# PSUM layout and issue order of the per-edge term products in the relational and pair passes: the tensor-engine producer, the vector-engine weighting, and the view they share

A Trainium2 kernel in raw Bass, reviewed for correctness before it was run.

## The reference

~~~python
import numpy as np
import jax
import jax.numpy as jnp
def _softmax(x, axis=-1):
    return jax.nn.softmax(x, axis=axis)
def _gelu(x):
    return jax.nn.gelu(x, approximate=True)
def _silu(x):
    return jax.nn.silu(x)
def _sigmoid(x):
    return jax.nn.sigmoid(x)
def _layernorm(x, axis=-1, eps=1e-05):
    m = jnp.mean(x, axis=axis, keepdims=True)
    v = jnp.var(x, axis=axis, keepdims=True)
    return (x - m) / jnp.sqrt(v + eps)
def _scatter_add(tgt, idx, src, axis=0):
    return tgt.at[idx].add(src)
def _segment_sum(src, seg, n):
    return jax.ops.segment_sum(src, seg, n)
kernel_name = 'mk_gnn_resnorm_d4_gnn_r64_986ae4'
def setup_inputs(seed: int=0):
    np.random.seed(seed)
    _w = jnp.asarray
    def _rec_inputs():
        import jax
        import jax.numpy as jnp
        _gk = jax.random.key(seed)
        x = -0.0005121 + 1.001 * jax.random.normal(jax.random.fold_in(_gk, 1), (100000, 64), jnp.float32)
        src = jax.random.randint(jax.random.fold_in(_gk, 2), (50000,), 0, 100000, jnp.int32)
        dst = jnp.minimum((100000 * jax.random.uniform(jax.random.fold_in(_gk, 3), (50000,)) ** 2.0).astype(jnp.int32), 99999)
        _o = jnp.argsort(dst, stable=True)
        src = src[_o]
        dst = dst[_o]
        edge_attr_8 = -0.000153872 + 1.00011 * jax.random.normal(jax.random.fold_in(_gk, 12), (50000, 8), jnp.float32)
        edge_type_8 = jax.random.randint(jax.random.fold_in(_gk, 13), (50000,), 0, 8, jnp.int32)
        edge_weight = 0.000937891 + 0.999965 * jax.random.normal(jax.random.fold_in(_gk, 14), (50000,), jnp.float32)
        return (x, src, dst, edge_attr_8, edge_type_8, edge_weight)
    x, src, dst, edge_attr_8, edge_type_8, edge_weight = _rec_inputs()
    def _L0_gnn_setup():
        import jax, jax.numpy as jnp
        import numpy as np
        N_NODES = 50000
        N_EDGES = 12500
        D_IN = 64
        D_H0 = 64
        D_H1 = 64
        N_RELS = 8
        N_BASES = 4
        def _rel_graph_conv(h, src, dst, etype, basis, coeff, loop_w, bias):
            W = jnp.einsum('rb,bio->rio', coeff, basis)
            XW = jnp.einsum('ni,rio->rno', h, W)
            m = XW[etype, src]
            agg = jax.ops.segment_sum(m, dst, num_segments=h.shape[0])
            return agg + h @ loop_w + bias
        key = jax.random.key(seed)
        ks = jax.random.split(key, 12)
        return {'x': jax.random.normal(ks[0], (N_NODES, D_IN), dtype=jnp.float32), 'src': jax.random.randint(ks[1], (N_EDGES,), 0, N_NODES, dtype=jnp.int64), 'dst': jax.random.randint(ks[2], (N_EDGES,), 0, N_NODES, dtype=jnp.int64), 'etype': jax.random.randint(ks[3], (N_EDGES,), 0, N_RELS, dtype=jnp.int64), 'basis1': jax.random.normal(ks[4], (N_BASES, D_IN, D_H0), dtype=jnp.float32) * 0.05, 'coeff1': jax.random.normal(ks[5], (N_RELS, N_BASES), dtype=jnp.float32), 'loop_w1': jax.random.normal(ks[6], (D_IN, D_H0), dtype=jnp.float32) * 0.05, 'bias1': jnp.zeros((D_H0,), dtype=jnp.float32), 'basis2': jax.random.normal(ks[7], (N_BASES, D_H0, D_H1), dtype=jnp.float32) * 0.05, 'coeff2': jax.random.normal(ks[8], (N_RELS, N_BASES), dtype=jnp.float32), 'loop_w2': jax.random.normal(ks[9], (D_H0, D_H1), dtype=jnp.float32) * 0.05, 'bias2': jnp.zeros((D_H1,), dtype=jnp.float32)}
    _L0_gnn_all = _L0_gnn_setup()
    _L0_gnn_in = {k: v for k, v in _L0_gnn_all.items() if k in ('basis1', 'coeff1', 'loop_w1', 'bias1', 'basis2', 'coeff2', 'loop_w2', 'bias2')}
    del _L0_gnn_all
    def _L1_gnn_setup():
        import jax, jax.numpy as jnp
        import numpy as np
        N_NODES = 20000
        N_EDGES = 15625
        C = 64
        H = 64
        N_BASIS = 8
        key = jax.random.key(seed)
        ks = jax.random.split(key, 10)
        def glorot(k, shape):
            fan_in, fan_out = (shape[0], shape[1])
            lim = np.sqrt(6.0 / (fan_in + fan_out)).astype(np.float32)
            return jax.random.uniform(k, shape, jnp.float32, -lim, lim)
        return {'p': jax.random.normal(ks[0], (N_NODES, C), jnp.float32), 'idx_i': jax.random.randint(ks[1], (N_EDGES,), 0, N_NODES), 'idx_j': jax.random.randint(ks[2], (N_EDGES,), 0, N_NODES), 'basis': jax.random.normal(ks[3], (N_EDGES, N_BASIS), jnp.float32), 'pp_W': glorot(ks[4], (C, C)), 'pp_b': jnp.zeros((C,), jnp.float32), 'pi_W1': glorot(ks[5], (2 * C, H)), 'pi_b1': jnp.zeros((H,), jnp.float32), 'pi_W2': glorot(ks[6], (H, H * N_BASIS)), 'ii_W': glorot(ks[7], (H, C)), 'ii_b': jnp.zeros((C,), jnp.float32)}
    _L1_gnn_all = _L1_gnn_setup()
    _L1_gnn_in = {k: v for k, v in _L1_gnn_all.items() if k in ('pp_W', 'pp_b', 'pi_W1', 'pi_b1', 'pi_W2', 'ii_W', 'ii_b')}
    del _L1_gnn_all
    def _L2_gnn_setup():
        import jax, jax.numpy as jnp
        import numpy as np
        N_NODES = 50000
        N_EDGES = 12500
        D = 64
        def _gnn_layer(nf, traj, src, dst, We, be, Wn, bn):
            ef = jnp.concatenate([nf[src], nf[dst], traj[:, None]], axis=-1)
            msg = jax.nn.leaky_relu(ef @ We.T + be, negative_slope=0.01)
            red = jax.ops.segment_sum(msg, dst, num_segments=nf.shape[0])
            h = jnp.concatenate([nf, red], axis=-1)
            return jax.nn.leaky_relu(h @ Wn.T + bn, negative_slope=0.01)
        key = jax.random.key(seed)
        ks = jax.random.split(key, 20)
        inp = {'nf': jax.random.normal(ks[0], (N_NODES, D), dtype=jnp.float32), 'traj': jax.random.normal(ks[1], (N_EDGES,), dtype=jnp.float32), 'src': jax.random.randint(ks[2], (N_EDGES,), 0, N_NODES), 'dst': jax.random.randint(ks[3], (N_EDGES,), 0, N_NODES)}
        s = 0.05
        for l in range(3):
            inp[f'We{l}'] = jax.random.normal(ks[4 + 4 * l], (D, 2 * D + 1), dtype=jnp.float32) * s
            inp[f'be{l}'] = jax.random.normal(ks[5 + 4 * l], (D,), dtype=jnp.float32) * s
            inp[f'Wn{l}'] = jax.random.normal(ks[6 + 4 * l], (D, 2 * D), dtype=jnp.float32) * s
            inp[f'bn{l}'] = jax.random.normal(ks[7 + 4 * l], (D,), dtype=jnp.float32) * s
        return inp
    _L2_gnn_all = _L2_gnn_setup()
    _L2_gnn_in = {k: v for k, v in _L2_gnn_all.items() if k in ('We0', 'be0', 'Wn0', 'bn0', 'We1', 'be1', 'Wn1', 'bn1', 'We2', 'be2', 'Wn2', 'bn2')}
    del _L2_gnn_all
    def _L3_gnn_setup():
        import jax, jax.numpy as jnp
        import numpy as np
        N_NODES = 100000
        N_EDGES = 50000
        N_RELS = 8
        F_IN = 64
        F_OUT = 64
        key = jax.random.key(seed)
        k1, k2, k3, k4, k5, k6 = jax.random.split(key, 6)
        X = jax.random.normal(k1, (N_NODES, F_IN), dtype=jnp.float32)
        W = jax.random.normal(k2, (N_RELS, F_IN, F_OUT), dtype=jnp.float32) * 0.1
        A = jax.random.uniform(k3, (N_EDGES,), dtype=jnp.float32)
        src = jax.random.randint(k4, (N_EDGES,), 0, N_NODES, dtype=jnp.int32)
        dst = jax.random.randint(k5, (N_EDGES,), 0, N_NODES, dtype=jnp.int32)
        etype = jax.random.randint(k6, (N_EDGES,), 0, N_RELS, dtype=jnp.int32)
        return {'X': X, 'W': W, 'A': A, 'src': src, 'dst': dst, 'etype': etype}
    _L3_gnn_all = _L3_gnn_setup()
    _L3_gnn_in = {k: v for k, v in _L3_gnn_all.items() if k in ('W',)}
    del _L3_gnn_all
    return {'x': x, 'src': src, 'dst': dst, 'edge_attr_8': edge_attr_8, 'edge_type_8': edge_type_8, 'edge_weight': edge_weight, 'L0_gnn_basis1': _L0_gnn_in['basis1'], 'L0_gnn_coeff1': _L0_gnn_in['coeff1'], 'L0_gnn_loop_w1': _L0_gnn_in['loop_w1'], 'L0_gnn_bias1': _L0_gnn_in['bias1'], 'L0_gnn_basis2': _L0_gnn_in['basis2'], 'L0_gnn_coeff2': _L0_gnn_in['coeff2'], 'L0_gnn_loop_w2': _L0_gnn_in['loop_w2'], 'L0_gnn_bias2': _L0_gnn_in['bias2'], 'L1_gnn_pp_W': _L1_gnn_in['pp_W'], 'L1_gnn_pp_b': _L1_gnn_in['pp_b'], 'L1_gnn_pi_W1': _L1_gnn_in['pi_W1'], 'L1_gnn_pi_b1': _L1_gnn_in['pi_b1'], 'L1_gnn_pi_W2': _L1_gnn_in['pi_W2'], 'L1_gnn_ii_W': _L1_gnn_in['ii_W'], 'L1_gnn_ii_b': _L1_gnn_in['ii_b'], 'L2_gnn_We0': _L2_gnn_in['We0'], 'L2_gnn_be0': _L2_gnn_in['be0'], 'L2_gnn_Wn0': _L2_gnn_in['Wn0'], 'L2_gnn_bn0': _L2_gnn_in['bn0'], 'L2_gnn_We1': _L2_gnn_in['We1'], 'L2_gnn_be1': _L2_gnn_in['be1'], 'L2_gnn_Wn1': _L2_gnn_in['Wn1'], 'L2_gnn_bn1': _L2_gnn_in['bn1'], 'L2_gnn_We2': _L2_gnn_in['We2'], 'L2_gnn_be2': _L2_gnn_in['be2'], 'L2_gnn_Wn2': _L2_gnn_in['Wn2'], 'L2_gnn_bn2': _L2_gnn_in['bn2'], 'L3_gnn_W': _L3_gnn_in['W']}
def reference(x, src, dst, edge_attr_8, edge_type_8, edge_weight, L0_gnn_basis1, L0_gnn_coeff1, L0_gnn_loop_w1, L0_gnn_bias1, L0_gnn_basis2, L0_gnn_coeff2, L0_gnn_loop_w2, L0_gnn_bias2, L1_gnn_pp_W, L1_gnn_pp_b, L1_gnn_pi_W1, L1_gnn_pi_b1, L1_gnn_pi_W2, L1_gnn_ii_W, L1_gnn_ii_b, L2_gnn_We0, L2_gnn_be0, L2_gnn_Wn0, L2_gnn_bn0, L2_gnn_We1, L2_gnn_be1, L2_gnn_Wn1, L2_gnn_bn1, L2_gnn_We2, L2_gnn_be2, L2_gnn_Wn2, L2_gnn_bn2, L3_gnn_W):
    import jax
    import jax.numpy as jnp
    def _L0_gnn_ref(x, src, dst, etype, basis1, coeff1, loop_w1, bias1, basis2, coeff2, loop_w2, bias2):
        import jax, jax.numpy as jnp
        import numpy as np
        N_NODES = 50000
        N_EDGES = 12500
        D_IN = 64
        D_H0 = 64
        D_H1 = 64
        N_RELS = 8
        N_BASES = 4
        def _rel_graph_conv(h, src, dst, etype, basis, coeff, loop_w, bias):
            W = jnp.einsum('rb,bio->rio', coeff, basis)
            XW = jnp.einsum('ni,rio->rno', h, W)
            m = XW[etype, src]
            agg = jax.ops.segment_sum(m, dst, num_segments=h.shape[0])
            return agg + h @ loop_w + bias
        h = _rel_graph_conv(x, src, dst, etype, basis1, coeff1, loop_w1, bias1)
        h = jax.nn.leaky_relu(h)
        h = _rel_graph_conv(h, src, dst, etype, basis2, coeff2, loop_w2, bias2)
        return h
    def _L1_gnn_ref(p, idx_i, idx_j, basis, pp_W, pp_b, pi_W1, pi_b1, pi_W2, ii_W, ii_b):
        import jax, jax.numpy as jnp
        import numpy as np
        N_NODES = 20000
        N_EDGES = 15625
        C = 64
        H = 64
        N_BASIS = 8
        p1 = jnp.tanh(p @ pp_W + pp_b)
        pair = jnp.concatenate([p1[idx_i], p1[idx_j]], axis=-1)
        h = pair @ pi_W1 + pi_b1
        h = (h @ pi_W2).reshape(-1, H, N_BASIS)
        i1 = jnp.einsum('ecb,eb->ec', h, basis)
        i2 = jnp.tanh(i1 @ ii_W + ii_b)
        return p.at[idx_i].add(i2)
    def _L2_gnn_ref(nf, traj, src, dst, We0, be0, Wn0, bn0, We1, be1, Wn1, bn1, We2, be2, Wn2, bn2):
        import jax, jax.numpy as jnp
        import numpy as np
        N_NODES = 50000
        N_EDGES = 12500
        D = 64
        def _gnn_layer(nf, traj, src, dst, We, be, Wn, bn):
            ef = jnp.concatenate([nf[src], nf[dst], traj[:, None]], axis=-1)
            msg = jax.nn.leaky_relu(ef @ We.T + be, negative_slope=0.01)
            red = jax.ops.segment_sum(msg, dst, num_segments=nf.shape[0])
            h = jnp.concatenate([nf, red], axis=-1)
            return jax.nn.leaky_relu(h @ Wn.T + bn, negative_slope=0.01)
        params = [(We0, be0, Wn0, bn0), (We1, be1, Wn1, bn1), (We2, be2, Wn2, bn2)]
        h = nf
        for We, be, Wn, bn in params:
            h = _gnn_layer(h, traj, src, dst, We, be, Wn, bn)
        return h
    def _L3_gnn_ref(X, W, A, src, dst, etype):
        import jax, jax.numpy as jnp
        import numpy as np
        N_NODES = 100000
        N_EDGES = 50000
        N_RELS = 8
        F_IN = 64
        F_OUT = 64
        XW = jnp.einsum('nf,rfo->rno', X, W)
        msg = XW[etype, src] * A[:, None]
        Y = jax.ops.segment_sum(msg, dst, num_segments=X.shape[0])
        return Y
    x = _layernorm(x + _L0_gnn_ref(x, src, dst, edge_type_8, L0_gnn_basis1, L0_gnn_coeff1, L0_gnn_loop_w1, L0_gnn_bias1, L0_gnn_basis2, L0_gnn_coeff2, L0_gnn_loop_w2, L0_gnn_bias2), axis=-1)
    x = _layernorm(x + _L1_gnn_ref(x, src, dst, edge_attr_8, L1_gnn_pp_W, L1_gnn_pp_b, L1_gnn_pi_W1, L1_gnn_pi_b1, L1_gnn_pi_W2, L1_gnn_ii_W, L1_gnn_ii_b), axis=-1)
    x = _layernorm(x + _L2_gnn_ref(x, edge_weight, src, dst, L2_gnn_We0, L2_gnn_be0, L2_gnn_Wn0, L2_gnn_bn0, L2_gnn_We1, L2_gnn_be1, L2_gnn_Wn1, L2_gnn_bn1, L2_gnn_We2, L2_gnn_be2, L2_gnn_Wn2, L2_gnn_bn2), axis=-1)
    x = _layernorm(x + _L3_gnn_ref(x, L3_gnn_W, edge_weight, src, dst, edge_type_8), axis=-1)
    return x
_drawn_inputs = setup_inputs
def setup_inputs(seed=0):
    import zlib
    import numpy as np
    out = dict(_drawn_inputs(seed))
    spreads = {'L0_gnn_bias1': (0.0, 0.1),
     'L0_gnn_bias2': (0.0, 0.1),
     'L1_gnn_pp_b': (0.0, 0.333),
     'L1_gnn_pi_b1': (0.0, 0.1),
     'L1_gnn_ii_b': (0.0, 0.1)}
    factors = {'L2_gnn_We0': 6.168,
     'L2_gnn_be0': 8.0,
     'L2_gnn_Wn0': 2.793,
     'L2_gnn_bn0': 8.0,
     'L2_gnn_We1': 4.859,
     'L2_gnn_be1': 27.195,
     'L2_gnn_bn1': 5.524,
     'L2_gnn_We2': 3.272,
     'L2_gnn_be2': 8.0}
    for name, (base, spread) in spreads.items():
        noise = np.random.default_rng([zlib.crc32(name.encode()), seed]).standard_normal(out[name].shape)
        drawn = base * np.exp(spread * noise) if base else spread * noise
        out[name] = jnp.asarray(drawn.astype(out[name].dtype))
    for name, factor in factors.items():
        out[name] = (out[name] * factor).astype(out[name].dtype)
    return out
~~~

## The kernel before

This version failed with a data race:

~~~text
PsumBankConflict: PSUM bank conflict (core 0): PE WRITE(spread) and the earlier PE WRITE(spread) both use PSUM bank 0, partitions 0-31, and nothing orders them: the earlier instruction is PE instruction #39 and engine PE is only synchronized with PE instructions through #38. PSUM collision: two Tensor Engine matmuls from different row tiles (stationary operands at SBUF partitions 0 and 64, tiling mode 64x128) write the same PSUM bank quadrant (partitions 0-127 and 0-127) without ordering. The PE array runs different row tiles of one tiling mode concurrently; on trn2 this is NRT error 1004 (PSUM_COLLISION) at 4 or more fp32 columns per matmul and silently wrong sums at 1-2 columns. Order the two with a semaphore wait, or put them on different banks. (neuron-cc's scheduler fences such pairs, in a pass concourse does not run; Tile serializes the accesses to each PSUM bank.)
Prior Instruction I-8790 :  PE Matmult wait:S[weighted]>=5 out=[dt.float32@spread_set:[[2048, 128], [1, 256]]] in=[dt.float32@bas1_set:[[256, 64], [1, 256]], dt.float32@XT_set:[[512, 64], [1, 128]]] start_tensor_calc=True stop_tensor_calc=True tile_size=(64, 128) tile_position=(0, 0) 
Current Instruction I-8791 :  PE Matmult out=[dt.float32@spread_set+256:[[2048, 128], [1, 256]]] in=[dt.float32@bas1_set+16384:[[256, 64], [1, 256]], dt.float32@XT_set+32768:[[512, 64], [1, 128]]] start_tensor_calc=True stop_tensor_calc=True tile_size=(64, 128) tile_position=(64, 0)  update:S[terms_ready]++1
~~~

Parts that the change does not touch are left out, as marked.

~~~python
from collections import namedtuple
from contextlib import ExitStack
import concourse.bass as bass
from concourse import mybir
F32 = mybir.dt.float32
BF16 = mybir.dt.bfloat16
I32 = mybir.dt.int32
ALU = mybir.AluOpType
ACT = mybir.ActivationFunctionType
AX = mybir.AxisListType
P = 128
D = 64
G = 4
W = G * P
K = 16
R = 8
NB = 4
SLOTS = 4
EPS = 1e-5
SLOPE = 0.01
SEED = 6
Group = namedtuple("Group", "n s i")
def build(nc, a, out):
    N = a["x"].shape[0]
    E = a["src"].shape[0]
    Q = -(-E // (2 * W)) * 2
    T = Q * G
    PF, PR = E // T, E % T
    PAD = 1 << 20
    assert N < PAD and W >= P
    CH = P * K
    FULL = N // CH
    TAILP = (N - FULL * CH) // K
    assert FULL * CH + TAILP * K == N
    CHUNKS = FULL + (TAILP > 0)
    PAIRS = -(-CHUNKS // 2)
    TB = -(-T // P)
    ctx = ExitStack()
    with ctx:
        def sb(name, shape, dt=F32):
            return ctx.enter_context(nc.sbuf_tensor(name, shape, dt))[tuple(slice(None) for _ in shape)]
        def ps(name, shape):
            return ctx.enter_context(nc.psum_tensor(name, shape, F32))[:, :]
        def dram(name, rows, cols=D):
            return nc.dram_tensor(name, [rows, cols], F32, kind="Internal").ap()
# ... lines 46 to 66 left out
        wet = [sb(f"wet{l}", [P, D]) for l in range(3)]
        bas1 = sb("bas1", [P, NB, D])
        bas2 = sb("bas2", [P, NB, D])
        w3 = sb("w3", [P, R, D])
        piw1 = sb("piw1", [P, D])
# ... lines 72 to 83 left out
        wnb_in = [sb(f"wnb_in{l}", [D, 2, D]) for l in range(3)]
        cf1 = sb("cf1", [P, R, NB])
        cf2 = sb("cf2", [P, R, NB])
        key = {"dst": sb("key_dst", [P, T]), "src": sb("key_src", [P, T])}
        ends = sb("ends", [P, Q, 2, G], I32)
# ... lines 89 to 92 left out
        attr = sb("attr", [P, T, R])
        coef1 = sb("coef1", [P, T, NB])
        coef2 = sb("coef2", [P, T, NB])
        coef3 = sb("coef3", [P, T, R])
        rows = [sb(f"rows{s}", [P, W]) for s in range(2)]
# ... lines 98 to 101 left out
        X = [sb(f"X{s}", [P, G, 2, D]) for s in range(2)]
# ... lines 103 to 106 left out
        XT = sb("XT", [P, W])
        hidT = sb("hidT", [D, W])
        hid = sb("hid", [P, G, D])
        raw = sb("raw", [P, G, D])
        rest = sb("rest", [P, G, D])
        parts = [sb(f"parts{s}", [P, G, 3, D], BF16) for s in range(2)]
        msg = sb("msg", [P, G, D])
        sumT = sb("sumT", [D, W])
        sums = [sb(f"sums{s}", [P, G, D]) for s in range(2)]
        big = [sb(f"big{s}", [P, 2 * K * D]) for s in range(2)]
        assert 5 * T <= 2 * K * D and TB * P <= 2 * K * D
        dst_in, src_in, typ_in, spare = (big[1][:, j * T:(j + 1) * T].bitcast(I32) for j in range(4))
        key_in = {"dst": dst_in, "src": src_in}
        work = big[1][:, 4 * T:5 * T]
        rowblk = big[0][:, 0:TB * P].rearrange("p (k w) -> p k w", w=P)
        terms = big[0].rearrange("p (k c) -> p k c", k=G)
        in1 = [sb(f"in1_{s}", [P, K, D]) for s in range(SLOTS)]
        in2 = [sb(f"in2_{s}", [P, K, D]) for s in range(SLOTS)]
        v = [sb(f"v{s}", [P, K, D]) for s in range(2)]
        vT = [big[s][:, 0:K * D] for s in range(2)]
        sq = [big[s][:, K * D:2 * K * D] for s in range(2)]
        o1 = [sb(f"o1_{s}", [P, K, D]) for s in range(2)] + [
            x.rearrange("p k w -> p (k w)").bitcast(F32).rearrange("p (k d) -> p k d", d=D) for x in same_b]
        o2 = [same[s // 2][:, 2 * (s % 2):2 * (s % 2) + 2, :].rearrange("p a (b d) -> p (a b) d", d=D)
              for s in range(SLOTS)]
        stat = [sb(f"stat{s}", [P, 5, K]) for s in range(SLOTS)]
        assert CHUNKS == Q // 2 and FULL == CHUNKS - 1
        HK = K // 2
        dense_x = [in1[s][:, 0:HK, :] for s in range(2)]
        dense_xT = [big[1][:, s * W:(s + 1) * W] for s in range(2)]
        dense_out = o1[0]
        nothing = in2[0]
        spread = ps("spread", [P, 4 * W])
        tp = [spread[:, 2 * W * s:2 * W * (s + 1)] for s in range(2)]
        mm = [ps(f"mm{s}", [P, 2 * W]) for s in range(2)]
        ps_hid = mm[0][:, 0:G * D]
        ps_hidT = mm[0][0:D, 0:W]
        ps_pair = mm[0][:, W:2 * W]
        ps_terms = {m: spread[:, 0:G * m * D].rearrange("p (k c) -> p k c", k=G) for m in (NB, R)}
        ps_parts = mm[1].rearrange("p (k c) -> p k c", k=G)[:, :, 0:3 * D]
        ps_sumT = tp[1][0:D, 0:W]
        ps_sum = mm[1][:, W:W + G * D]
        ps_dense_T = {"rel": mm[0][:, 0:W], "mlp": mm[1][:, 0:W]}
        ps_dense = {"rel": spread[:, 2 * W:3 * W], "mlp": spread[:, 0:W]}
        def node(src, prep, outs, mat=None, shift=None, src2=None, add=False, tanh=False):
            return dict(kind="node", src=src, src2=src2, prep=prep, mat=mat, shift=shift, add=add, tanh=tanh, outs=outs)
        def edge(kind, table, to, by="dst", **more):
            for name in ("rank", "dense", "fill"):
                more.setdefault(name, None)
            return dict(kind=kind, table=table, to=to, by=by, rows={"mlp": 0, "rel": 1, "pair": 0}[kind],
                        behind={"mlp": 2, "rel": 4, "pair": 4}[kind], **more)
        def dense(src, mat, shift, leaky):
            return dict(src=src, mat=mat, shift=shift, leaky=leaky)
        passes = [
            edge("rel", a["x"], base1, coef=coef1, mat=bas1, terms=NB, act=False, rank="dst",
                 dense=dense(a["x"], loop1, "L0_gnn_bias1", False), fill=(base2, a["x"])),
            edge("rel", base1, base2, coef=coef2, mat=bas2, terms=NB, act=True, rank="src",
                 dense=dense(base1, loop2, "L0_gnn_bias2", True)),
            node(base2, "norm", [(base3, "o1"), (p1, "o2")], ppw, "L1_gnn_pp_b", tanh=True),
            edge("pair", p1, base3, by="src", coef=attr, mat=fold, terms=R, act=False),
            node(base3, "norm", [(mlp1, "o1"), (x2, "o2")], wna[0], "L2_gnn_bn0"),
            edge("mlp", x2, mlp1, layer=0, act=False, fill=(mlp2, None)),
            edge("mlp", mlp1, mlp2, layer=1, act=True,
                 dense=dense(mlp1, wna[1], "L2_gnn_bn1", True), fill=(mlp3, None)),
            edge("mlp", mlp2, mlp3, layer=2, act=True, dense=dense(mlp2, wna[2], "L2_gnn_bn2", True)),
            node(mlp3, "leaky add norm", [(x3, "o1"), (base4, "o1")], src2=x2),
            edge("rel", x3, base4, coef=coef3, mat=w3, terms=R, act=False),
            node(base4, "norm", [(out, "o1")]),
        ]
        def sem(name):
            return ctx.enter_context(nc.semaphore(name))
        class Count:
            def __init__(self, name, start):
                self.sem, self.at, self.total = sem(name), [], start
        counts = {}
# ... lines 182 to 195 left out
        per_item = ["dense_turned", "dense_moved", "dense_made", "dense_done", "dense_activated", "activated", "added", "summed", "averaged", "centered", "squared", "sq_summed",
                    "rooted", "inverted", "normed", "doubled", "transposed", "moved", "multiplied", "biased",
                    "completed", "tanhed",
                    "compared", "x_used", "pair_transposed", "pair_moved", "hid_ready", "hid_moved", "terms_ready",
                    "weighted", "reduced", "msg_biased", "msg_made", "high_made", "rest_made", "mid_made",
                    "parts_made", "msg_moved", "ranked", "flagged", "gap_taken", "target_made", "edge_term", "edge_biased", "hid_summed", "sumT_ready", "sumT_moved", "sum_ready", "sum_moved"]
        c = {n: counted(n) for n in per_item}
        pool_past = sem("pool_past")
        sp_past = sem("sp_past")
        def does_mm(q):
            return q["mat"] is not None
        for q in passes:
            for x in counts.values():
# ... lines 209 to 223 left out
            else:
                ends_of = 1 if q["kind"] == "rel" else 2
                for s in range(2):
                    rows_in[s].total += 16 * (Q // 2)
# ... lines 228 to 233 left out
                used += ["pair_transposed", "pair_moved"]
                if q["kind"] in ("rel", "pair"):
                    used += ["terms_ready", "weighted", "reduced", "high_made", "rest_made", "mid_made", "parts_made"]
                if q["kind"] in ("pair", "mlp"):
                    used += ["hid_ready"]
# ... lines 239 to 250 left out
                for n in used:
                    c[n].total += Q * (2 if n in ("terms_ready", "weighted") else 1)
        spare_writes = list(zip([base1, base2, base3, mlp1, mlp2, mlp3, base4],
                                [stored[0], stored[1], stored[2], stored[3], scattered[0], scattered[1], dense_added]))
# ... lines 255 to 278 left out
        for t, w in ((bas1, a["L0_gnn_basis1"]), (bas2, a["L0_gnn_basis2"]), (w3, a["L3_gnn_W"])):
            for h in range(2):
                note(t[h * D:(h + 1) * D, :, :], w.rearrange("r i o -> i r o"))
        note(pib1, a["L1_gnn_pi_b1"].unsqueeze(1))
        note(piw1[:, :], a["L1_gnn_pi_W1"][:, :])
        note(piw2[:, :], a["L1_gnn_pi_W2"][:, :])
# ... lines 285 to 294 left out
        for t, s in ((key_in["dst"], a["dst"]), (key_in["src"], a["src"]), (typ_in, a["edge_type_8"]),
                     (weight, a["edge_weight"])):
            note(t[0:PF, :], s[0:PF * T].rearrange("(p t) -> p t", t=T))
            if PR:
                note(t[PF:PF + 1, 0:PR], s[PF * T:E].unsqueeze(0))
        note(attr[0:PF, :, :], a["edge_attr_8"][0:PF * T, :].rearrange("(p t) b -> p t b", t=T))
        if PR:
            note(attr[PF:PF + 1, 0:PR, :], a["edge_attr_8"][PF * T:E, :].unsqueeze(0))
        def chunk_rows(t, at, parts):
            if isinstance(at, int):
                return t[at * CH:at * CH + parts * K, :].rearrange("(p k) d -> p k d", k=K)
            return t[bass.ds(at * CH, CH), :].rearrange("(p k) d -> p k d", k=K)
        def behind(g, lag, count=Q):
            s = (g.s - lag) % 2
# ... lines 309 to 333 left out
        def _(sp):
# ... lines 335 to 345 left out
            for n, q in enumerate(passes):
# ... lines 347 to 362 left out
                else:
# ... lines 364 to 367 left out
                    def load(g, q=q, n=n, table=table, tgt=tgt):
# ... lines 369 to 373 left out
                        if old:
# ... lines 375 to 377 left out
                            sp.wait_ge(scattered[old.s].sem, scattered[old.s].at[n] + 16 * G * old.i)
                            sp.dma_start(sidx[old.s], tgt[:, bass.ds(old.n * G, G)]).then_inc(sidx_in[old.s].sem, 16)
                        if at:
                            sp.wait_ge(c["compared"].sem, item("compared", n, at.n - 1))
# ... lines 382 to 497 left out
        def _(dve):
# ... lines 499 to 514 left out
            for e, name in enumerate(("src", "dst")):
                link(vec.tensor_copy(key[name][:, :], key_in[name][:, :]))
                link(vec.scalar_tensor_tensor(out=ends[:, :, e, :], in0=key[name].rearrange("p (q t) -> p q t", t=G),
                                              scalar=float(N), in1=key[name].rearrange("p (q t) -> p q t", t=G),
                                              op0=ALU.is_lt, op1=ALU.mult))
                link(vec.tensor_tensor(gap[name], spare, key[name], ALU.subtract))
            link(vec.tensor_scalar(pad, key["dst"], float(N), None, ALU.is_ge))
            link(vec.tensor_copy(work[:, :], typ_in[:, :]))
            for r in range(R):
                link(vec.tensor_scalar(coef3[:, :, r], work[:, :], float(r), None, ALU.is_equal))
            for cf, coef in ((cf1, coef1), (cf2, coef2)):
                for b in range(NB):
                    link(vec.tensor_scalar(coef[:, :, b], coef3[:, :, 0], cf[:, 0, b:b + 1], None, ALU.mult))
                    for r in range(1, R):
                        link(vec.scalar_tensor_tensor(out=coef[:, :, b], in0=coef3[:, :, r], scalar=cf[:, r, b:b + 1],
                                                      in1=coef[:, :, b], op0=ALU.mult, op1=ALU.add))
            link(vec.tensor_tensor(coef3[:, :, :], coef3[:, :, :], weight.unsqueeze(2).to_broadcast([P, T, R]),
                                   ALU.mult))
            for b in range(R):
                link(vec.tensor_copy(piw2b[:, b, :], piw2.rearrange("f (c b) -> f c b", b=R)[:, :, b]))
            for l in range(3):
                link(vec.tensor_copy(wet_in[:, l, :], we_in[l][:, 2 * D:2 * D + 1].to_broadcast([D, P])))
            dve.sem_inc(weights_in, 1)
            dve.wait_ge(product, 1)
# ... lines 539 to 560 left out
            for n, q in enumerate(passes):
# ... lines 562 to 565 left out
                if q["kind"] == "node":
# ... lines 567 to 572 left out
                    def chunks(g, q=q, n=n, prep=prep, n_in=n_in):
# ... lines 574 to 578 left out
                        if prep in ("leaky", "leaky add norm"):
                            for ch, s, _, i in group:
# ... lines 581 to 583 left out
                                sig(vec.scalar_tensor_tensor(out=v[s % 2][:, :, :], in0=in1[s][:, :, :], scalar=SLOPE,
                                                             in1=in1[s][:, :, :], op0=ALU.mult, op1=ALU.max),
                                    "activated")
                        if prep == "leaky add norm":
# ... lines 588 to 591 left out
                        if "norm" in prep:
# ... lines 593 to 598 left out
                            for ch, s, _, i in group:
                                after("summed", ch + 1)
                                sig(vec.tensor_scalar(stat[s][:, 1, :], stat[s][:, 0, :], -1.0 / D, None, ALU.mult),
                                    "averaged")
                            for ch, s, _, i in group:
# ... lines 604 to 624 left out
                        if "norm" in prep:
# ... lines 626 to 628 left out
                            for ch, s, _, i in group:
# ... lines 630 to 634 left out
                                else:
                                    to = o2[s] if does_mm(q) else o1[s]
                                    free(s, i)
                                sig(vec.tensor_tensor(to[:, :, :], in1[s][:, :, :], bc_d(stat[s][:, 4, :]), ALU.mult),
                                    "normed")
                    pairs(dve, 1 if does_mm(q) else 0, chunks)
                else:
                    for s in range(SLOTS):
                        dve.wait_ge(stored[s].sem, stored[s].at[n])
                    ends_of = 1 if q["kind"] == "rel" else 2
                    tok = key[q["by"]]
                    matrix = same if q["kind"] == "mlp" else same_b
                    def compare(g, tok=tok, q=q, matrix=matrix):
                        dve.wait_ge(rows_in[g.s].sem, rows_in[g.s].at[n] + 16 * (g.i + 1))
                        after("sumT_ready" if q["kind"] == "mlp" else "sum_ready", g.n - 1)
                        for k in range(G):
                            last = vec.tensor_scalar(matrix[g.s][:, k, :], rows[g.s],
                                                     tok[:, bass.ds(g.n * G + k, 1)], None, ALU.is_equal)
                        sig(last, "compared")
                    def activate(g, q=q, ends_of=ends_of):
                        if q["act"]:
                            dve.wait_ge(gathered[g.s].sem, gathered[g.s].at[n] + 16 * G * ends_of * (g.i + 1))
                            x = X[g.s] if ends_of == 2 else X1[g.s]
                            sig(vec.scalar_tensor_tensor(out=x, in0=x, scalar=SLOPE, in1=x, op0=ALU.mult, op1=ALU.max),
                                "activated")
                    def rank(g, q=q):
                        name = q["rank"]
                        if name == "src":
                            dve.wait_ge(rows2_in[g.s].sem, rows2_in[g.s].at[n] + 16 * (g.i + 1))
                        row = rows[g.s] if name == "dst" else rows2[g.s]
                        for k in range(G):
                            m = (k + 1) * P
                            last = vec.scalar_tensor_tensor(
                                out=same[g.s][:, k, 0:m], in0=row[:, 0:m], scalar=key[name][:, bass.ds(g.n * G + k, 1)],
                                in1=ramp[:, W - m:W], op0=ALU.is_equal, op1=ALU.mult,
                                accum_out=cnt[g.s][:, 0, k:k + 1])
                        sig(last, "ranked")
                        at = bass.ds(g.n * G, G)
                        after("ranked", g.n + 1)
                        sig(vec.scalar_tensor_tensor(out=cnt[g.s][:, 0, :], in0=cnt[g.s][:, 0, :], scalar=0.5,
                                                     in1=pad[:, at], op0=ALU.is_gt, op1=ALU.max), "flagged")
                        after("flagged", g.n + 1)
                        sig(vec.tensor_tensor(cnt[g.s][:, 1, :], cnt[g.s][:, 0, :], gap[name][:, at], ALU.mult),
                            "gap_taken")
                        after("gap_taken", g.n + 1)
                        sig(vec.tensor_tensor(target[name][:, at], cnt[g.s][:, 1, :], key[name][:, at], ALU.add),
                            "target_made")
                    def weigh(g, q=q):
                        m = q["terms"]
                        after("reduced", g.n)
                        for h in range(2):
                            k = 2 * h
                            after("terms_ready", 2 * g.n + h + 1)
                            cf = q["coef"][:, bass.ds(g.n * G + k, 2), :].unsqueeze(3).to_broadcast([P, 2, m, D])
                            sig(vec.tensor_tensor(
                                terms[:, k:k + 2, 0:m * D].rearrange("p k (r d) -> p k r d", d=D),
                                ps_terms[m][:, k:k + 2, :].rearrange("p k (r d) -> p k r d", d=D), cf, ALU.mult),
                                "weighted")
                        after("weighted", 2 * g.n + 2)
                        after("rest_made", g.n)
                        if q["kind"] == "pair":
                            after("msg_biased", g.n)
                        sig(vec.tensor_reduce(raw, terms[:, :, 0:m * D].rearrange("p k (r d) -> p k d r", d=D),
                                              AX.X, ALU.add), "reduced")
                        if q["kind"] == "pair":
                            after("reduced", g.n + 1)
                            after("msg_made", g.n)
                            sig(vec.tensor_tensor(hid, raw, bc_k(bias["L1_gnn_ii_b"], G), ALU.add), "msg_biased")
                    def part_rest(g, q=q):
                        m = msg if q["kind"] == "pair" else raw
                        after("high_made", g.n + 1)
                        after("parts_made", g.n)
                        sig(vec.tensor_tensor(rest, m, parts[g.s][:, :, 0, :], ALU.subtract), "rest_made")
                    def part_low(g):
                        after("mid_made", g.n + 1)
                        sig(vec.tensor_tensor(parts[g.s][:, :, 2, :], rest, parts[g.s][:, :, 1, :], ALU.subtract),
                            "parts_made")
                    def join_sums(g):
                        after("sum_ready", g.n + 1)
                        dve.wait_ge(scattered[g.s].sem, scattered[g.s].at[n] + 16 * G * g.i)
                        sig(vec.tensor_reduce(sums[g.s], ps_parts.rearrange("p k (c d) -> p k d c", d=D), AX.X,
                                              ALU.add), "sum_moved")
                    def dense_leaky(h):
                        dve.wait_ge(dense_in[h.s].sem, dense_in[h.s].at[n] + 16 * (h.i + 1))
                        x = dense_x[h.s]
                        sig(vec.scalar_tensor_tensor(out=x, in0=x, scalar=SLOPE, in1=x, op0=ALU.mult, op1=ALU.max),
                            "dense_activated")
                    def dense_finish(h, q=q):
                        after("dense_made", h.n + 1)
                        dve.wait_ge(dense_added.sem, dense_added.at[n] + 16 * h.i)
                        sig(vec.tensor_tensor(dense_out[:, h.s * HK:(h.s + 1) * HK, :],
                                              ps_dense[kind].rearrange("p (k d) -> p k d", d=D),
                                              bc_k(bias[q["dense"]["shift"]], HK), ALU.add), "dense_done")
                    def both(g, q=q):
                        do[kind](g)
                        if q["dense"]:
                            if q["dense"]["leaky"] and behind(g, 1):
                                dense_leaky(behind(g, 1))
                            if behind(g, 3):
                                dense_finish(behind(g, 3))
                    def rel(g, q=q):
                        if behind(g, 2):
                            part_rest(behind(g, 2))
# ... lines 738 to 759 left out
                    def mlp(g, q=q):
# ... lines 761 to 763 left out
                        after("msg_moved", g.n)
                        sig(vec.tensor_tensor(hid, bc_k(wet[q["layer"]], G), bc_d(weight[:, bass.ds(g.n * G, G)]),
                                              ALU.mult), "edge_term")
                        after("edge_term", g.n + 1)
                        sig(vec.tensor_tensor(hid, hid, bc_k(bias[f"L2_gnn_be{q['layer']}"], G), ALU.add),
# ... lines 769 to 775 left out
                        after("sumT_ready", g.n)
                        sig(vec.scalar_tensor_tensor(out=msg, in0=hid, scalar=SLOPE, in1=hid, op0=ALU.mult,
                                                     op1=ALU.max), "msg_moved")
                    kind, do = q["kind"], {"rel": rel, "pair": pair, "mlp": mlp}
                    steps(dve, 3 if q["dense"] or kind != "mlp" else 0, both)
        @block.scalar
        def _(act):
# ... lines 783 to 786 left out
            act.dma_start(base1[0:FULL * CH, :].rearrange("(c p k) d -> p c (k d)", p=P, k=K),
                          nothing.rearrange("p k d -> p (k d)").unsqueeze(1).to_broadcast([P, FULL, K * D])
                          ).then_inc(filled.sem, 16)
            act.dma_start(chunk_rows(base1, FULL, TAILP), nothing[0:TAILP, :, :]).then_inc(filled.sem, 16)
            act.wait_ge(setup_done, 1)
            for n, q in enumerate(passes):
# ... lines 793 to 822 left out
                else:
                    def move_pair(g, q=q):
                        after("pair_transposed", g.n + 1)
                        if q["kind"] == "rel":
                            after("terms_ready", 2 * g.n)
                        else:
                            after("hid_ready", g.n)
                        cols = W // 2 if q["kind"] == "rel" else W
                        sig(sc.copy(XT[:, 0:cols], ps_pair[:, 0:cols]), "pair_moved")
                    def move_hidden(g):
                        after("hid_ready", g.n + 1)
                        after("terms_ready", 2 * g.n)
                        sig(sc.activation(hidT, ps_hidT, ACT.Identity, bias=pib1), "hid_moved")
                    def part_high(g, q=q):
                        if q["kind"] == "pair":
# ... lines 838 to 848 left out
                    def move_sums(g):
                        after("sum_ready", g.n + 1)
                        act.wait_ge(scattered[g.s].sem, scattered[g.s].at[n] + 16 * G * g.i)
                        sig(sc.copy(sums[g.s].rearrange("p k d -> p (k d)"), ps_sum), "sum_moved")
                    def rel(g):
                        if behind(g, 2):
                            part_high(behind(g, 2))
# ... lines 856 to 880 left out
                    def both(g, q=q):
# ... lines 882 to 884 left out
                        if q["fill"] and g.s == 0 and behind(g, 0):
                            to, rows_of = q["fill"]
                            m = part_of(g)
                            act.dma_start(chunk_rows(to, g.i, m), nothing[0:m, :, :] if rows_of is None else
                                          chunk_rows(rows_of, g.i, m)).then_inc(filled.sem, 16)
                    kind, do = q["kind"], {"rel": rel, "pair": pair, "mlp": mlp}
                    steps(act, 1 if kind == "mlp" and not q["dense"] else 2, both)
        @block.tensor
        def _(pe):
            te = nc.tensor
            for name in by_pe:
                pe.sem_inc(c[name].sem, SEED)
            pe.wait_ge(weights_in, 1)
            for l in range(3):
                te.transpose(tp[0][:, l * D:(l + 1) * D], we_in[l][:, 0:2 * D], ident[0:D, 0:D])
            for l in range(3):
                last = te.matmul(tp[0][:, (3 + l) * D:(4 + l) * D], wet_in[:, l, :], ident[0:D, 0:D],
                                 start=True, stop=True)
            last.then_inc(product, 1)
            for l in range(3):
                te.transpose(tp[1][:, l * D:(l + 1) * D], wna_in[l][:, :, :].rearrange("p h d -> p (h d)"),
                             ident[0:D, 0:D])
            for l in range(3):
                last = te.transpose(tp[1][:, (3 + l) * D:(4 + l) * D],
                                    wnb_in[l][:, :, :].rearrange("p h d -> p (h d)"), ident[0:D, 0:D])
            last.then_inc(product, 1)
            for b in range(R):
                last = te.transpose(mm[0][0:D, b * D:(b + 1) * D], piw2b[:, b, :], ident[0:D, 0:D])
            last.then_inc(product, 1)
            pe.wait_ge(turned, 1)
            for b in range(R):
                last = te.matmul(mm[1][0:D, b * D:(b + 1) * D], piw2t[:, b, :], iiw, start=True, stop=True)
            last.then_inc(product, 1)
            for j, name in enumerate(("dst", "src")):
                for k in range(TB):
                    m = min(P, T - k * P)
                    last = te.transpose(tp[j][0:m, k * P:(k + 1) * P], key[name][:, k * P:k * P + m], ident[:, :])
                last.then_inc(product, 1)
            pe.wait_ge(setup_done, 1)
            for n, q in enumerate(passes):
# ... lines 925 to 928 left out
                if q["kind"] == "node":
# ... lines 930 to 932 left out
                    def chunks(g, q=q, n=n, n_in=n_in):
                        for ch, s, _, i in before(g):
# ... lines 935 to 944 left out
                            for k in range(K // 2):
                                last = te.transpose(tp[s % 2][:, k * P:(k + 1) * P],
                                                    x[:, 2 * k:2 * k + 2, :].rearrange("p k d -> p (k d)"), ident[:, :])
                            sig(last, "transposed")
                        for ch, s, _, i in before(g):
                            after("moved", ch + 1)
                            after("biased", ch - 1)
                            for k in range(K // 2):
                                last = te.matmul(mm[s % 2][:, k * P:(k + 1) * P], vT[s % 2][:, k * P:(k + 1) * P],
                                                 q["mat"][:, :], start=True, stop=True)
                            sig(last, "multiplied")
                    pairs(pe, 0, chunks)
                else:
                    ends_of = 1 if q["kind"] == "rel" else 2
                    def turn_pair(g, q=q, ends_of=ends_of):
                        if q["act"]:
                            after("activated", g.n + 1)
                        else:
                            pe.wait_ge(gathered[g.s].sem, gathered[g.s].at[n] + 16 * G * ends_of * (g.i + 1))
                        after("pair_moved", g.n)
                        x = X[g.s].rearrange("p k e d -> p (k e d)")
                        for k in range(G * ends_of // 2):
                            last = te.transpose(ps_pair[:, k * P:(k + 1) * P], x[:, k * P:(k + 1) * P], ident)
                        sig(last, "pair_transposed")
                        after("pair_transposed", g.n + 1)
                        pe.sem_inc(c["x_used"].sem, 1)
                    def hidden(g, q=q):
                        after("pair_moved", g.n + 1)
                        after("hid_summed", g.n)
                        for k in range(G):
                            last = te.matmul(ps_hid[:, k * D:(k + 1) * D], XT[:, k * P:(k + 1) * P], we[q["layer"]],
                                             start=True, stop=True)
                        sig(last, "hid_ready")
                    def hidden_turned(g):
                        after("pair_moved", g.n + 1)
                        after("hid_moved", g.n)
                        sig(te.matmul(ps_hidT, piw1, XT, start=True, stop=True), "hid_ready")
                    def make_terms(g, q=q):
                        after("pair_moved" if q["kind"] == "rel" else "hid_moved", g.n + 1)
                        mat = q["mat"].rearrange("p r d -> p (r d)")
                        for k in range(G):
                            if q["kind"] == "rel":
                                h = k % 2 * D
                                x, w = XT[h:h + D, k // 2 * P:(k // 2 + 1) * P], mat[h:h + D, :]
                            else:
                                x, w = hidT[:, k * P:(k + 1) * P], mat
                            if k % 2 == 0:
                                after("weighted", 2 * g.n - 1 + k // 2)
                            last = te.matmul(ps_terms[q["terms"]][:, k, :], x, w, start=True, stop=True)
                            if k % 2:
                                sig(last, "terms_ready")
                    def add_up(g):
                        after("parts_made", g.n + 1)
                        after("compared", g.n + 1)
                        after("sum_moved", g.n)
                        for t in range(G):
                            for k in range(G):
                                last = te.matmul(ps_parts[:, t, :], same_b[g.s][:, k, t * P:(t + 1) * P],
                                                 parts[g.s][:, k, :, :].rearrange("p c d -> p (c d)"),
                                                 start=(k == 0), stop=(k == G - 1))
                        sig(last, "sum_ready")
                    def add_up_turned(g):
                        after("msg_moved", g.n + 1)
                        after("compared", g.n + 1)
                        after("sumT_moved", g.n)
                        for k in range(G):
                            last = te.matmul(ps_sumT, msg[:, k, :], same[g.s][:, k, :],
                                             start=(k == 0), stop=(k == G - 1))
                        sig(last, "sumT_ready")
                    def project(g, q=q):
                        after("sumT_moved", g.n + 1)
                        after("sum_moved", g.n)
                        for k in range(G):
                            last = te.matmul(ps_sum[:, k * D:(k + 1) * D], sumT[:, k * P:(k + 1) * P],
                                             wnb[q["layer"]], start=True, stop=True)
                        sig(last, "sum_ready")
                    def rel(g):
                        if behind(g, 3):
                            add_up(behind(g, 3))
                        if behind(g, 0):
                            turn_pair(g)
                            make_terms(g)
                    def pair(g):
                        if behind(g, 3):
                            add_up(behind(g, 3))
                        if behind(g, 0):
                            turn_pair(g)
# ... lines 1032 to 1044 left out
                    def dense_multiply(h, q=q):
                        after("dense_moved", h.n + 1)
                        after("dense_done", h.n)
                        for k in range(HK // 2):
                            last = te.matmul(ps_dense[kind][:, k * P:(k + 1) * P],
                                             dense_xT[h.s][:, k * P:(k + 1) * P], q["dense"]["mat"],
                                             start=True, stop=True)
                        sig(last, "dense_made")
                    def dense_turn(h, q=q):
# ... lines 1054 to 1058 left out
                        for k in range(HK // 2):
                            last = te.transpose(ps_dense_T[kind][:, k * P:(k + 1) * P],
                                                dense_x[h.s][:, 2 * k:2 * k + 2, :].rearrange("p k d -> p (k d)"), ident)
                        sig(last, "dense_turned")
                    def both(g, q=q):
# ... lines 1064 to 1068 left out
                        do[kind](g)
                    kind, do = q["kind"], {"rel": rel, "pair": pair, "mlp": mlp}
                    steps(pe, 3 if q["dense"] or kind != "mlp" else 1, both)
_INS = ["x", "src", "dst", "edge_attr_8", "edge_type_8", "edge_weight",
# ... lines 1073 to 1077 left out
def kernel(**inputs):
# ... lines 1079 to 1083 left out
    for name in _INS:
        v = np.ascontiguousarray(inputs[name])
        arrays["in_" + name] = v
        aps[name] = nc.dram_tensor("in_" + name, v.shape, mybir.dt.from_np(v.dtype), kind="ExternalInput").ap()
    shape = inputs["x"].shape
    out = nc.dram_tensor("out_x", shape, mybir.dt.float32, kind="ExternalOutput").ap()
# ... lines 1090 to 1092 left out
~~~

## The change

The relational passes turn two 64-wide token groups with one transpose, so their term matmuls use the lower or the upper 64 rows of the PE array. The change regroups the four products of an item by row half `h`, not by consecutive `k`. Each half then fills its own PSUM banks and the two row tiles never share one. The weighting step reads one half at a time and writes the products back to the `terms` slots in the old token order, with coefficients picked to match.

~~~diff
--- before.py
+++ after.py
@@ -141,9 +141,9 @@
         mm = [ps(f"mm{s}", [P, 2 * W]) for s in range(2)]
         ps_hid = mm[0][:, 0:G * D]
         ps_hidT = mm[0][0:D, 0:W]
         ps_pair = mm[0][:, W:2 * W]
-        ps_terms = {m: spread[:, 0:G * m * D].rearrange("p (k c) -> p k c", k=G) for m in (NB, R)}
+        ps_terms = {m: spread[:, 0:G * m * D].rearrange("p (h j c) -> p h j c", h=2, j=2) for m in (NB, R)}
         ps_parts = mm[1].rearrange("p (k c) -> p k c", k=G)[:, :, 0:3 * D]
         ps_sumT = tp[1][0:D, 0:W]
         ps_sum = mm[1][:, W:W + G * D]
         ps_dense_T = {"rel": mm[0][:, 0:W], "mlp": mm[1][:, 0:W]}
@@ -682,14 +682,15 @@
                     def weigh(g, q=q):
                         m = q["terms"]
                         after("reduced", g.n)
                         for h in range(2):
-                            k = 2 * h
                             after("terms_ready", 2 * g.n + h + 1)
-                            cf = q["coef"][:, bass.ds(g.n * G + k, 2), :].unsqueeze(3).to_broadcast([P, 2, m, D])
+                            cf = q["coef"][:, bass.ds(g.n * G, G), :].rearrange("p (j h) r -> p h j r", h=2)[:, h, :, :]
+                            cf = cf.unsqueeze(3).to_broadcast([P, 2, m, D])
                             sig(vec.tensor_tensor(
-                                terms[:, k:k + 2, 0:m * D].rearrange("p k (r d) -> p k r d", d=D),
-                                ps_terms[m][:, k:k + 2, :].rearrange("p k (r d) -> p k r d", d=D), cf, ALU.mult),
+                                terms.rearrange("p (j h) c -> p h j c", h=2)[:, h, :, 0:m * D]
+                                .rearrange("p j (r d) -> p j r d", d=D),
+                                ps_terms[m][:, h, :, :].rearrange("p j (r d) -> p j r d", d=D), cf, ALU.mult),
                                 "weighted")
                         after("weighted", 2 * g.n + 2)
                         after("rest_made", g.n)
                         if q["kind"] == "pair":
@@ -981,19 +982,17 @@
                         sig(te.matmul(ps_hidT, piw1, XT, start=True, stop=True), "hid_ready")
                     def make_terms(g, q=q):
                         after("pair_moved" if q["kind"] == "rel" else "hid_moved", g.n + 1)
                         mat = q["mat"].rearrange("p r d -> p (r d)")
-                        for k in range(G):
-                            if q["kind"] == "rel":
-                                h = k % 2 * D
-                                x, w = XT[h:h + D, k // 2 * P:(k // 2 + 1) * P], mat[h:h + D, :]
-                            else:
-                                x, w = hidT[:, k * P:(k + 1) * P], mat
-                            if k % 2 == 0:
-                                after("weighted", 2 * g.n - 1 + k // 2)
-                            last = te.matmul(ps_terms[q["terms"]][:, k, :], x, w, start=True, stop=True)
-                            if k % 2:
-                                sig(last, "terms_ready")
+                        for h in range(2):
+                            after("weighted", 2 * g.n - 1 + h)
+                            for j in range(2):
+                                if q["kind"] == "rel":
+                                    x, w = XT[h * D:(h + 1) * D, j * P:(j + 1) * P], mat[h * D:(h + 1) * D, :]
+                                else:
+                                    x, w = hidT[:, (2 * j + h) * P:(2 * j + h + 1) * P], mat
+                                last = te.matmul(ps_terms[q["terms"]][:, h, j, :], x, w, start=True, stop=True)
+                            sig(last, "terms_ready")
                     def add_up(g):
                         after("parts_made", g.n + 1)
                         after("compared", g.n + 1)
                         after("sum_moved", g.n)
~~~

## The check

The check is the build for the chip, then a run in the instruction-level simulator with its race detector on. The run must end, and the outputs must be finite and agree with the reference within bounds. The ways it can end:

A. it passes
B. a data race: two accesses to the same memory (SBUF, PSUM or DRAM) that nothing orders, a PSUM bank conflict among them
C. a semaphore race: a wait that different increments can meet, or an increment or clear that is not ordered with a wait and can change what the wait sees
D. deadlock or hang: instructions wait on each other for ever, whether the build finds the cycle, the simulator stops, or the run times out
E. NaN or inf turns up in an output or on the way
F. wrong values: finite, but they differ from the reference by more than the check allows
G. a read of memory that was never written or still holds another tile's data, or an access out of bounds
H. the build refuses the kernel: no space, an operand or instruction that the hardware rules do not allow, or a check of the builder such as low-precision accumulation
I. the chip stops the program with an error

## The review, before the run

**PE against PE on `spread` (the reported fault).** The new view is `"p (h j c) -> p h j c"`.
- With `NB` there are 1024 columns and c=256. Half 0 is columns 0-511 (bank 0) and half 1 is 512-1023 (bank 1).
- With `R` c=512. Half 0 takes banks 0-1, half 1 takes banks 2-3, and each matmul fills exactly one bank.
- In a rel pass, half 0 reads `XT[0:64]` and half 1 reads `XT[64:128]`, so each bank sees a single row tile.
- The dense product of the rel passes sits in bank 2 and runs only with `NB`. It contracts 128 rows.

**Across passes.** Row tile 64 writes bank 1 in the first two rel passes and banks 2-3 in the last one. K=64 row-0 work touches those banks in the pair pass (all four), in setup (bank 2) and in the last rel pass (bank 1). `add_up` waits on `parts_made`, which follows the last `weighted`, which follows the last `terms_ready`. PE is therefore ordered behind its own term matmuls before the next pass reuses the banks.

**PE against DVE.** Item g, half h, produces `terms_ready` number 2g+h+1, and `weigh` waits for exactly that. `weighted` also rises twice per item. The producer waits `after("weighted", 2 * g.n - 1 + h)`. For h=0 that is 2(g-1)+1, the previous half 0 read. For h=1 it is 2(g-1)+2, the previous half 1 read. Totals are `Q * 2` for both names. At g=0 the thresholds are 5 and 6 against a seed of 6, so nothing stalls. While DVE reads half 0, PE writes only half 1's banks.

**Signal order.** The two `terms_ready` increments now come from different row tiles. The Trainium skill's tensor-engine page says matmuls start and complete in program order, so count 2g+1 means half 0. A detector that lets row tiles complete out of order could object; this is a small risk.

**Index mapping.** Transpose j puts token group 2j in partitions 0-63 and 2j+1 in 64-127, so (h, j) is k=2j+h.
- The pair branch uses `hidT[:, (2 * j + h) * P:...]`, the same k.
- The coefficients use `"p (j h) r -> p h j r"` at index h, giving k=2j+h.
- The output uses `terms.rearrange("p (j h) c -> p h j c", h=2)[:, h]`, giving k=2j+h.
- `tensor_reduce` still reads `terms` in plain k order, so `raw` keeps its token order.

**`terms` in SBUF.** The two DVE writes are now interleaved: k=0,2 and then k=1,3. They share no byte. Only a detector that compares hulls would see a clash, and nothing orders the two writes. `after("reduced", g.n)` guards reuse and `after("weighted", 2 * g.n + 2)` guards the reduction.

**`XT`, `hidT`.** In the rel passes `move_pair`, and in the pair pass `move_hidden`, waits on `terms_ready` 2g, which covers both halves of the previous item.

**Operand shapes.** This place deserves the least trust. The old `cf` could merge (k r) into one dimension. The new one cannot: j steps 2m, r steps 1, d steps 0, and the start is register-held. That is three free dimensions. The skill's DVE scalar-operand page names the tensor-tensor layout as three 3-D patterns, and its SBUF page counts only steps along the partition, so it fits. Rearranging a dynamically sliced access pattern is already done in `chunk_rows`. A further integer index adds only a constant offset.

**Accumulate bits.** Every term matmul has `start=True, stop=True`. The second one in a bank clears bits and leaves the first one's data, and nothing accumulates there.

**Deadlock.** Counts and wait order match the earlier code. In the rel passes PE makes item g-1's terms before it needs anything from item g.

**Numerics.** The same products are summed in the same order.

The remaining doubt is that the earlier version stopped at its first item, so later code was not exercised by that run.

Chances: A 74, B 8, C 3, D 3, E 1, F 4, G 2, H 4, I 1.

Forecast: A

## The result

The version passed the check.

## Why

**What the earlier run decides.** The failing message names `I-8790` at `tile_position=(0, 0)` writing `spread_set`, and `I-8791` at `tile_position=(64, 0)` writing `spread_set+256`. `I-8790` waits for `S[weighted]>=5`, which is `SEED` 6 plus `2 * 0 - 1`, and reads `bas1`. It is therefore the first item of the first pass, at k=0, and the next matmul is k=1. Both outputs are 256 columns wide, so columns 0-255 and 256-511 shared the 512-column bank 0.

**Bank layout.** With `"p (h j c) -> p h j c"` and `NB`, half 0 takes columns 0-511 and half 1 takes 512-1023. The term matmuls of row tile 0 write only bank 0 and those of row tile 64 only bank 1. With `R`, half 0 takes banks 0-1 and half 1 takes banks 2-3. Reordering the loop while keeping the old `(k c)` view would not have helped: with `NB`, k=0 and k=1 would still share bank 0 from two row tiles.

**PE against DVE.** There are Q = 98 items per edge pass (E = 50000, W = 512). `terms_ready` and `weighted` each rise twice per item, 196 in all, which matches `Q * (2 if n in ("terms_ready", "weighted") else 1)`. PE refills half h only after `after("weighted", 2 * g.n - 1 + h)`, the count reached when the previous item's same half has been read. DVE reads half h only after `after("terms_ready", 2 * g.n + h + 1)`. Moving `sig(last, "terms_ready")` into the j loop would give four increments per item. DVE could then read half 0 once its first product was done, with the second still unfinished.

**Token order.** Transposed group j puts token group 2j in the lower 64 rows and 2j+1 in the upper, so (h, j) is k = 2j+h. Four places must agree:
- the `XT` slice `XT[h * D:(h + 1) * D, j * P:(j + 1) * P]`;
- the pair branch `hidT[:, (2 * j + h) * P:(2 * j + h + 1) * P]`;
- the coefficients `"p (j h) r -> p h j r"`;
- the output `terms.rearrange("p (j h) c -> p h j c", h=2)`.

All give 2j+h, and `tensor_reduce` then reads `terms` in plain k order. Had the coefficients kept `bass.ds(g.n * G + k, 2)`, half 0 would have paired groups 0 and 2 with the weights of groups 0 and 1. The values would be finite and wrong, with no race to report.

**Reuse of the other buffers.** In the rel passes `move_pair`, and in the pair pass `move_hidden`, waits for `terms_ready` 2g, both halves of the previous item, before overwriting `XT` or `hidT`; in the pair pass `XT` is guarded by `hid_ready`. The two interleaved writes to `terms` share no byte, and `after("weighted", 2 * g.n + 2)` puts the reduction behind both.

**Operand shape.** The new coefficient view needs three free dimensions with steps 2m, 1 and 0 and a register-held start. The build accepted it.

**Not settled.** No run of a version with only part of the change is shown, so the slips above are read from the code, not run. The earlier run stopped at its first item and shows nothing about later items or passes; only the passing run covers them. Some links between one pass's term matmuls and the next pass's use of the same banks lie in lines left out, so that chain rests on the clean detector as much as on code that can be read here.

## On a chip

No run on a chip is shown. The tool message says that the PE array runs different row tiles of one tiling mode concurrently and that an unordered clash on one bank quadrant is NRT error 1004 at 4 or more fp32 columns per matmul; by the code, the two row tiles of an item now write separate banks. The pass leaves open whether the chip shows the same order between the two halves' `terms_ready` increments, and whether it handles the new strided coefficient operand as the simulator does.

## The review in hindsight

The forecast was right. The deciding step was to put column numbers on the new view: "Half 0 is columns 0-511 (bank 0) and half 1 is 512-1023 (bank 1)", then to add that "each bank sees a single row tile". That removes the pair named in the failure message.

The second deciding step was to carry k = 2j+h through the transpose, the pair branch, the coefficients and the output. A mismatch there, such as in the coefficients, can pass the race detector and show up only as wrong values.

The threshold count was also worked out for g = 0, 5 and 6 against a seed of 6, and the printed wait of 5 agrees with it.

One point was stated more firmly than the visible code allows. The cross-pass argument says that `parts_made` "follows the last `weighted`", but the links `high_made` and `mid_made` sit in lines left out. `part_rest` and `part_low` wait on them, yet what those two wait on is not visible. The conclusion fits the pass.

## What to carry to other kernels

When matmuls with K=64 read different partition halves, list for every PSUM bank which row tiles write it, because the race detector reports two row tiles of one tiling mode that write one bank quadrant without ordering, even at disjoint columns. If the fix permutes a layout, trace one index formula through the producer, the coefficients, the output and the later reduction; a permuted coefficient need not raise a race. Recount increments per trip and the first-trip thresholds whenever a loop around a signal is regrouped.
